# A change to a kernel

A Trainium2 kernel in raw Bass. Each change is traced through the code before it is run; then its result is given, and at the end why.

## The inputs

From the reference program:

~~~python
kernel_name = 'mk_seq_preln_d4_jaxref_r8_87b3b8'
~~~

The reference program's inputs, by name, type and shape:

~~~text
L0_attn_x: float32 [1, 2048, 128]
L0_attn_Wq: float32 [128, 128]
L0_attn_bq: float32 [128]
L0_attn_Wk: float32 [128, 128]
L0_attn_bk: float32 [128]
L0_attn_Wv: float32 [128, 128]
L0_attn_bv: float32 [128]
L0_attn_Wo: float32 [128, 128]
L0_attn_bo: float32 [128]
L0_ffn_W1: float32 [512, 128]
L0_ffn_W2: float32 [128, 512]
L0_ffn_ln_g: float32 [128]
L0_ffn_ln_b: float32 [128]
L0_ffn_router_W: float32 [64, 128]
L0_ffn_router_b: float32 [64]
L0_ffn_raw_U: float32 [64, 128]
L0_ffn_raw_V: float32 [64, 128]
L0_ffn_gamma: float32 [1, 1, 128]
L1_attn_Wq: float32 [128, 128]
L1_attn_bq: float32 [128]
L1_attn_Wk: float32 [128, 128]
L1_attn_bk: float32 [128]
L1_attn_Wv: float32 [128, 128]
L1_attn_bv: float32 [128]
L1_attn_Wo: float32 [128, 128]
L1_attn_bo: float32 [128]
L1_ffn_w1: float32 [128, 512]
L1_ffn_b1: float32 [512]
L1_ffn_w2: float32 [512, 128]
L1_ffn_b2: float32 [128]
L2_attn_Wq: float32 [128, 1024]
L2_attn_Wk: float32 [128, 256]
L2_attn_Wv: float32 [128, 256]
L2_attn_Wo: float32 [1024, 128]
L2_ffn_gate_w: float32 [128, 8]
L2_ffn_w1: float32 [8, 128, 512]
L2_ffn_b1: float32 [8, 512]
L2_ffn_w2: float32 [8, 512, 128]
L2_ffn_b2: float32 [8, 128]
L2_ffn_gamma: float32 [128]
L2_ffn_beta: float32 [128]
L3_attn_w_att_val: float32 [16, 8, 8]
L3_attn_wv_w: float32 [128, 128]
L3_attn_wv_b: float32 [128]
L3_attn_out_w: float32 [128, 128]
L3_attn_out_b: float32 [128]
L3_ffn_norm_scale: float32 [128]
L3_ffn_gate_w: float32 [128, 8]
L3_ffn_gate_b: float32 [8]
L3_ffn_mlp1_w: float32 [8, 128, 512]
L3_ffn_mlp1_b: float32 [8, 512]
L3_ffn_mlp2_w: float32 [8, 256, 128]
L3_ffn_mlp2_b: float32 [8, 128]
~~~

## The kernel

This version passes the check below. Parts that the changes do not touch are left out, as marked.

~~~python
from contextlib import ExitStack
import numpy as np
import concourse.bass as bass
from concourse import mybir
ALU = mybir.AluOpType
ACT = mybir.ActivationFunctionType
AX = mybir.AxisListType
F32 = mybir.dt.float32
F16 = mybir.dt.float16
P = 128
S = 2048
H = 16
CW = 512
CH = S // CW
TT = S // P
QK_BOUND = 2.0 ** 10
# ... lines 17 to 22 stand in the diff
    def clear():
        nc.clear_and_free_semaphores(taken)
        nc.all_engine_barrier()
    def sem(n):
        taken.append(nc.alloc_semaphore(f"{name}_{n}"))
        return taken[-1]
    ctx.callback(clear)
    return sem
def after(eng, sem, value):
    if not (isinstance(value, int) and value <= 0):
        eng.wait_ge(sem, value)
def normalise(nc, psum, name, src, dst, mean_w, pick, eps, centre=True, gain=None, shift=None):
    with ExitStack() as ctx:
        def sb(n, shape, dt=F32):
            return ctx.enter_context(nc.sbuf_tensor(f"{name}_{n}", shape, dt))
        sem = stage_semaphores(nc, ctx, name)
        centred = sb("centred", [P, S]) if centre else src
        squares = sb("squares", [P, S])
        spread = sb("spread", [P, CW])
        scale = sb("scale", [P, CW])
        eps_col = sb("eps_col", [P, 1])
        affine = sb("affine", [P, 2])
        affine_in = sem("affine_in")
        eps_set = sem("eps_set")
        mean_ready = sem("mean_ready")
        centred_ready = sem("centred_ready")
        squares_ready = sem("squares_ready")
        var_ready = sem("var_ready")
        spread_ready = sem("spread_ready")
        scale_ready = sem("scale_ready")
        picked = sem("picked")
        unit_ready = sem("unit_ready")
        VAR_BANK = CH
        def half(k):
            return slice(k * CW // 2, (k + 1) * CW // 2)
        block = ctx.enter_context(nc.Block())
        def part(t, c):
            return t[:, c * CW:(c + 1) * CW]
        @block.sync
        def _(sp):
            if gain is not None:
                sp.dma_start(affine[:, 0:1], gain).then_inc(affine_in, 16)
                if shift is not None:
                    sp.dma_start(affine[:, 1:2], shift).then_inc(affine_in, 16)
        @block.tensor
        def _(pe):
# ... lines 69 to 78 left out
            for k in range(2):
                pe.wait_ge(scale_ready, k + 1)
                for c in range(CH):
                    nc.tensor.matmul(psum[:, k * CH + c, 0:CW // 2], pick[:, c * P:(c + 1) * P],
                                     scale[:, half(k)], start=True, stop=True).then_inc(picked, 1)
        @block.scalar
        def _(act):
# ... lines 86 to 91 left out
            nc.scalar.activation(spread[:, :], psum[:, VAR_BANK, :], ACT.Sqrt,
                                 bias=eps_col[:, :]).then_inc(spread_ready, 1)
        @block.vector
        def _(dve):
# ... lines 96 to 102 left out
            for k in range(2):
                nc.vector.reciprocal(scale[:, half(k)], spread[:, half(k)]).then_inc(scale_ready, 1)
# ... lines 105 to 108 left out
            for k in range(2):
                for c in range(CH):
                    at = slice(c * CW + half(k).start, c * CW + half(k).stop)
                    dve.wait_ge(picked, k * CH + (c + 1))
                    if gain is None:
                        nc.vector.tensor_tensor(dst[:, at], centred[:, at], psum[:, k * CH + c, 0:CW // 2],
                                                ALU.mult).then_inc(unit_ready, 1)
                    else:
                        nc.vector.scalar_tensor_tensor(dst[:, at], centred[:, at], affine[:, 0:1],
                                                       psum[:, k * CH + c, 0:CW // 2], ALU.mult, ALU.mult
                                                       ).then_inc(unit_ready, 1)
            if shift is not None:
                for c in range(CH):
                    dve.wait_ge(unit_ready, CH + c + 1)
                    nc.vector.tensor_scalar(part(dst, c), part(dst, c), affine[:, 1:2], None, ALU.add)
def project_narrow(nc, psum, name, xn, mean_w, wq, wk, bq, bk, turned, rope, q_dram, k_dram,
                   preset=None):
    with ExitStack() as ctx:
        def sb(n, shape, dt=F32):
            return ctx.enter_context(nc.sbuf_tensor(f"{name}_{n}", shape, dt))
        sem = stage_semaphores(nc, ctx, name)
# ... lines 130 to 172 left out
        def _(sp):
            for dst, src in loads:
                sp.dma_start(dst, src).then_inc(w_in, 16)
# ... lines 176 to 180 left out
            for n, (i, c) in enumerate(tiles):
                sp.wait_ge(low_ready, n + 1)
                dst = (q_dram, k_dram)[i][:, :, c * CW:(c + 1) * CW]
                sp.dma_start(dst.rearrange("n p w -> p n w"), parts[:, n, :, :]).then_inc(stored, 16)
# ... lines 185 to 200 left out
        def _(act):
# ... lines 202 to 207 left out
            def biased(n):
                act.wait_ge(proj_ready, n + 1)
                nc.scalar.activation(value[:, n, :], psum[:, n % 2, :], ACT.Identity,
                                     bias=b[:, tiles[n][0]:tiles[n][0] + 1]).then_inc(value_ready, 1)
            def high(n):
                act.wait_ge(value_ready, n + 1)
                act.wait_ge(factor_ready, 2)
                nc.scalar.activation(parts[:, n, 0, :], value[:, n, :], ACT.Identity,
                                     scale=factor[:, tiles[n][0]:tiles[n][0] + 1]).then_inc(high_ready, 1)
# ... lines 217 to 221 left out
        def _(dve):
            done = [0]
            def link(ins):
                done[0] += 1
                ins.then_inc(step, 1)
                dve.wait_ge(step, done[0])
            def turn(n):
# ... lines 229 to 232 left out
                nc.vector.scalar_tensor_tensor(by_cos[:, n % 4, :], psum[:, n % 2, :], b[:, i:i + 1], cos[:, at],
                                               ALU.add, ALU.mult)
                nc.vector.scalar_tensor_tensor(by_sin[:, n % 4, :], psum[:, 2 + n % 2, :], b_turned[:, i:i + 1],
                                               sin[:, at], ALU.add, ALU.mult).then_inc(turned_done, 1)
            def low(n):
                i = tiles[n][0]
                dve.wait_ge(high_ready, n + 1)
                nc.vector.scalar_tensor_tensor(parts[:, n, 1, :], value[:, n, :], factor[:, i:i + 1],
                                               parts[:, n, 0, :], ALU.mult, ALU.subtract).then_inc(low_ready, 1)
            dve.wait_ge(rows_in, 32)
            link(nc.vector.tensor_tensor(b_squares[:, :, :], b_row[:, :, :], b_row[:, :, :], ALU.mult))
            dve.wait_ge(norms_ready, 1)
            link(nc.vector.scalar_tensor_tensor(bounds[:, :, :],
                                                psum[:, NORM_BANK, 0:2 * P].rearrange("p (i n) -> p i n", i=2),
                                                float(P * P), b_squares[:, :, :], ALU.mult, ALU.add))
# ... lines 248 to 250 left out
            nc.vector.tensor_tensor(ratio[:, :], unit[:, 0:1], bound[:, 1:2], ALU.mult).then_inc(ratio_ready, 1)
# ... lines 252 to 255 left out
            nc.vector.tensor_scalar(factor[:, :], unit[:, :], HALF_SCALE, None, ALU.mult).then_inc(factor_ready, 2)
# ... lines 257 to 271 left out
        def _(pool):
# ... lines 273 to 278 left out
            if rope is not None:
                for n in range(len(tiles)):
                    pool.wait_ge(turned_done, n + 1)
                    nc.gpsimd.tensor_tensor(value[:, n, :], by_cos[:, n % 4, :], by_sin[:, n % 4, :],
                                            ALU.add).then_inc(value_ready, 1)
def narrow_attention(nc, psum, name, xn, x, ident16, q_all, k_all, v_ext, q_dram, k_dram, wv, wo, bo, bv,
                     inv_dram):
    G = H // 4
# ... lines 287 to 297 left out
    with ExitStack() as ctx:
        def sb(n, shape, dt=F32):
            return ctx.enter_context(nc.sbuf_tensor(f"{name}_{n}", shape, dt))
        sem = stage_semaphores(nc, ctx, name)
# ... lines 302 to 337 left out
        order = [("bias", 0, 0)]
# ... lines 339 to 357 left out
        def _(sp):
            def load(dst_all, src, rows, groups, at, loaded):
                for j in range(4):
                    for r, part in enumerate(rows):
                        n = len(groups)
                        dst = dst_all[32 * j + 8 * r:32 * j + 8 * r + 8, :].rearrange("d (g t) -> d g t", g=G)
                        heads = src[part, :, at].rearrange("(g j d) t -> j d g t", g=G, j=4)[j]
                        sp.dma_start(dst[:, groups[0]:groups[0] + n, at],
# ... lines 366 to 410 left out
        def _(pe):
# ... lines 412 to 460 left out
            nc.tensor.matmul(psum[:, bank(("bias", 0, 0)), 0:1], w_dense[:, :], b_v[:, :],
# ... lines 462 to 497 left out
        def _(act):
            act.wait_ge(w_in, 64)
            act.wait_ge(ring_ready, 1)
            nc.scalar.activation(b_all[:, :], psum[:, bank(("bias", 0, 0)), 0:1], ACT.Identity,
                                 bias=b_o[:, :]).then_inc(ring_taken, 1)
# ... lines 503 to 515 left out
            def add_bias(c, part):
                act.wait_ge(ring_ready, entry["y", c, part] + 1)
                after(act, x_ready, c)
                nc.scalar.activation(y_sb[:, part * YW:(part + 1) * YW], psum[:, bank(("y", c, part)), 0:YW],
                                     ACT.Identity, bias=b_all[:, :]).then_inc(ring_taken, 1)
            copy_rows(0)
            for s in range(STEPS + PV_LAG):
                if s < STEPS:
                    for j in J_ORDER:
# ... lines 525 to 527 left out
                        nc.scalar.activation(probs[:, 4 * (s % SLOTS) + j, :], psum[:, bank(("score", s, j)), :],
                                             ACT.Exp, scale=float(8 ** -0.5) / HALF_SCALE ** 2).then_inc(ring_taken, 1)
# ... lines 530 to 539 left out
        def _(dve):
# ... lines 541 to 546 left out
            def split_max(u):
# ... lines 548 to 553 left out
                nc.vector.tensor_scalar(max_parts[:, 0:16], neg_max[:, :], 1.0 / ROW_UNIT, None,
                                        ALU.mult).then_inc(neg_step, 1)
                dve.wait_ge(neg_step, 2 * u + 2)
                nc.vector.scalar_tensor_tensor(max_parts[:, 16:32], neg_max[:, :], 1.0 / ROW_UNIT,
                                               max_parts[:, 0:16], ALU.mult, ALU.subtract).then_inc(parts_ready, 1)
# ... lines 559 to 572 left out
        def _(pool):
            nc.gpsimd.memset(w_o[:, :, :], 0.0).then_inc(inverse_clear, 1)
            nc.gpsimd.memset(inverse_all[:, :, :], 0.0).then_inc(inverse_clear, 1)
            for c in range(CH):
                pool.wait_ge(inverse_in, 64 * (c + 1))
                for g in range(G):
                    nc.gpsimd.tensor_tensor(o_sb[:, c % 2, g, :], o_sb[:, c % 2, g, :], inverse_all[:, g, :],
                                            ALU.mult).then_inc(scaled, 1)
                pool.wait_ge(ring_taken, entry["y", c, len(Y_STEPS) - 1] + 1)
                at = slice(c * CW, (c + 1) * CW)
                nc.gpsimd.tensor_tensor(x[:, at], x[:, at], y_sb[:, :], ALU.add).then_inc(x_ready, 1)
def project_wide(nc, psum, name, xn, mean_w, wq, wk, rope, q_hi, q_lo, k_hi, k_lo, exp_scale):
# ... lines 585 to 588 left out
    with ExitStack() as ctx:
        def sb(n, shape, dt=F32):
            return ctx.enter_context(nc.sbuf_tensor(f"{name}_{n}", shape, dt))
        sem = stage_semaphores(nc, ctx, name)
# ... lines 593 to 634 left out
        def _(sp):
            for dst, src in loads:
                sp.dma_start(dst, src).then_inc(w_in, 16)
# ... lines 638 to 663 left out
        def _(act):
# ... lines 665 to 667 left out
            nc.scalar.activation(bound[:, :], bound[:, :], ACT.Sqrt, scale=2.0 * P * P).then_inc(root_ready, 1)
# ... lines 669 to 672 left out
        def _(dve):
            done = [0]
            def link(ins):
                done[0] += 1
                ins.then_inc(step, 1)
                dve.wait_ge(step, done[0])
# ... lines 679 to 681 left out
            done[0] = 2
# ... lines 683 to 687 left out
            link(nc.vector.tensor_scalar(factor[:, :], unit[:, :], QK_BOUND, None, ALU.mult))
            link(nc.vector.tensor_tensor(both[:, :], factor[:, 0:1], factor[:, 1:2], ALU.mult))
            link(nc.vector.reciprocal(exp_scale[:, :], both[:, :]))
            link(nc.vector.tensor_scalar(exp_scale[:, :], exp_scale[:, :], 0.125, None, ALU.mult))
            for t in (w, w_turned):
                for k, at in ((0, slice(0, QJ)), (1, slice(QJ, J))):
                    nc.vector.tensor_scalar(t[:, at, :], t[:, at, :], factor[:, k:k + 1], None,
                                            ALU.mult).then_inc(weights_ready, 1)
            dve.wait_ge(tables_in, 32)
            def turn(t):
# ... lines 698 to 700 left out
                nc.vector.tensor_tensor(by_cos[:, t % R, :], psum[:, t % 2, :], cos[:, at], ALU.mult)
                nc.vector.tensor_tensor(by_sin[:, t % R, :], psum[:, 2 + t % 2, :], sin[:, at],
                                        ALU.mult).then_inc(turned_done, 1)
# ... lines 704 to 715 left out
        def _(pool):
# ... lines 717 to 720 left out
            for t in range(len(tiles)):
# ... lines 722 to 724 left out
                nc.gpsimd.tensor_tensor(value[:, t % R, :], by_cos[:, t % R, :], by_sin[:, t % R, :],
                                        ALU.add).then_inc(value_ready, 1)
# ... lines 727 to 730 left out
def wide_attention(nc, psum, name, xn, x, ident16, q_hi, q_lo, k_hi, k_lo, exp_scale, wv, wo, inv_dram):
    G = H // 4
# ... lines 733 to 741 left out
    with ExitStack() as ctx:
        def sb(n, shape, dt=F32):
            return ctx.enter_context(nc.sbuf_tensor(f"{name}_{n}", shape, dt))
        sem = stage_semaphores(nc, ctx, name)
# ... lines 746 to 922 left out
        def _(act):
# ... lines 924 to 944 left out
            for s in range(STEPS + PV_LAG):
                if s < STEPS:
                    for j in range(4):
# ... lines 948 to 953 left out
                        nc.scalar.activation(probs[:, 4 * (s % SLOTS) + j, :], psum[:, bank(("score", s, j)), :],
                                             ACT.Exp, scale=exp_scale).then_inc(ring_taken, 1)
# ... lines 956 to 967 left out
        def _(dve):
# ... lines 969 to 973 left out
            def split_max(u):
# ... lines 975 to 980 left out
                nc.vector.tensor_scalar(max_parts[:, 0:16], neg_max[:, :], 1.0 / MAX_UNIT, None,
                                        ALU.mult).then_inc(neg_step, 1)
                dve.wait_ge(neg_step, 2 * u + 2)
                nc.vector.scalar_tensor_tensor(max_parts[:, 16:32], neg_max[:, :], 1.0 / MAX_UNIT,
                                               max_parts[:, 0:16], ALU.mult, ALU.subtract).then_inc(parts_ready, 1)
            def add_up(s, j):
                u, kt = s // TT, s % TT
                if kt == 0:
                    return
                if kt == 1 and u > 1:
                    dve.wait_ge(ring_ready, entry["sum", u - 2, 0] + 1)
                dve.wait_ge(ring_taken, entry["score", s, j + 1] + 1)
                if kt > 1:
                    dve.wait_ge(dve_added, adds_through(s - 1) - 1 + j // 2)
                at = 4 * ((s - 1) % SLOTS) + j
                before = probs[:, at:at + 2, :] if kt == 1 else sums[:, u % 2, j:j + 2, :]
                at = 4 * (s % SLOTS) + j
                nc.vector.tensor_tensor(sums[:, u % 2, j:j + 2, :], before, probs[:, at:at + 2, :],
                                        ALU.add).then_inc(dve_added, 1)
# ... lines 1000 to 1003 left out
            for p in range(STEPS + OFF + 1):
# ... lines 1005 to 1007 left out
                if 1 <= s <= STEPS:
                    add_up(s - 1, 0)
# ... lines 1010 to 1013 left out
                if 1 <= s <= STEPS:
                    add_up(s - 1, 2)
# ... lines 1016 to 1019 left out
        def _(pool):
            def scale_out(u):
                pool.wait_ge(inverse_in, 64 * (u + 1))
                pool.wait_ge(o_copied, 2 * (u + 1))
                for b in range(2):
                    nc.gpsimd.tensor_tensor(o_sb[:, b, :], o_sb[:, b, :], inverse_all[:, b, :],
                                            ALU.mult).then_inc(scaled, 1)
            def add_y(u):
# ... lines 1028 to 1030 left out
                nc.gpsimd.tensor_tensor(x[:, at], x[:, at], y_sb[:, :], ALU.add).then_inc(x_ready, 1)
# ... lines 1032 to 1041 left out
def mlp(nc, psum, name, xn, w1_dram, b1_dram, w2_dram, b2_dram, x):
    HB = 4
    with ExitStack() as ctx:
        def sb(n, shape, dt=F32):
            return ctx.enter_context(nc.sbuf_tensor(f"{name}_{n}", shape, dt))
        sem = stage_semaphores(nc, ctx, name)
        w1 = sb("w1", [P, HB * P])
        w2 = sb("w2", [P, HB, P])
        b1 = sb("b1", [P, HB])
        b2 = sb("b2", [P, 1])
        hidden = sb("hidden", [P, HB, CW])
        w_in = sem("w_in")
        b_clear = sem("b_clear")
        h_ready = sem("h_ready")
        h_done = sem("h_done")
        y_ready = sem("y_ready")
        y_part = sem("y_part")
        x_ready = sem("x_ready")
        loads = [(w1[:, :], w1_dram), (w2[:, :, :], w2_dram)]
        if b1_dram is not None:
            loads += [(b1[:, :], b1_dram), (b2[:, :], b2_dram)]
        block = ctx.enter_context(nc.Block())
        @block.sync
        def _(sp):
            for dst, src in loads:
                sp.dma_start(dst, src).then_inc(w_in, 16)
        @block.tensor
        def _(pe):
            pe.wait_ge(w_in, 16 * len(loads))
            units = [(c, j) for c in range(CH) for j in range(HB)]
            def out(n):
                c, j = units[n]
                pe.wait_ge(h_done, n + 1)
                nc.tensor.matmul(psum[:, CH + c, :], w2[:, j, :], hidden[:, j, :], start=j == 0,
                                 stop=j == HB - 1).then_inc(y_part, 1)
            for n, (c, j) in enumerate(units):
                after(pe, h_done, n - 1)
                nc.tensor.matmul(psum[:, n % 2, :], w1[:, j * P:(j + 1) * P], xn[:, c * CW:(c + 1) * CW],
                                 start=True, stop=True).then_inc(h_ready, 1)
# ... lines 1081 to 1084 left out
        def _(act):
# ... lines 1086 to 1089 left out
            for c in range(CH):
                for j in range(HB):
                    act.wait_ge(h_ready, n + 1)
                    after(act, y_part, n - HB + 1)
                    nc.scalar.activation(hidden[:, j, :], psum[:, n % 2, :], ACT.Gelu,
                                         bias=b1[:, j:j + 1]).then_inc(h_done, 1)
                    n += 1
        @block.vector
        def _(dve):
            dve.wait_ge(w_in, 16 * len(loads))
            if b1_dram is None:
                nc.vector.memset(b2[:, :], 0.0).then_inc(y_ready, 1)
                nc.vector.memset(b1[:, :], 0.0).then_inc(b_clear, 1)
                dve.wait_ge(y_ready, 1)
            for c in range(CH):
                dve.wait_ge(y_part, HB * (c + 1))
                at = slice(c * CW, (c + 1) * CW)
                nc.vector.scalar_tensor_tensor(x[:, at], psum[:, CH + c, :], b2[:, 0:1], x[:, at],
                                               ALU.add, ALU.add).then_inc(x_ready, 1)
def route(nc, psum, name, t, w_dram, b_dram, E, gates_t, ident, kind):
    with ExitStack() as ctx:
        def sb(n, shape, dt=F32):
            return ctx.enter_context(nc.sbuf_tensor(f"{name}_{n}", shape, dt))
        sem = stage_semaphores(nc, ctx, name)
# ... lines 1114 to 1160 left out
        def _(dve):
# ... lines 1162 to 1167 left out
            for i in range(TT):
# ... lines 1169 to 1171 left out
                else:
                    ins = nc.vector.tensor_tensor(logits[:, i, :], psum[:, i % 4, 0:E], b[:, :], ALU.add)
# ... lines 1174 to 1176 left out
            if kind == "latent":
                link(nc.vector.tensor_scalar(t1[:, :, :], logits[:, :, :], 10.0, -10.0, ALU.min, ALU.max))
                link(nc.vector.tensor_scalar(t2[:, :, :], t1[:, :, :], -1.0, None, ALU.mult))
                nc.vector.tensor_tensor(t3[:, :, :], t1[:, :, :], t2[:, :, :], ALU.min).then_inc(act_in, 1)
                dve.wait_ge(act_out, 1)
                link(nc.vector.tensor_scalar(t3[:, :, :], t2[:, :, :], 1.0, None, ALU.add))
                nc.vector.tensor_scalar(logits[:, :, :], t3[:, :, :], -1.0, None, ALU.add).then_inc(act_in, 1)
                dve.wait_ge(act_in, 2)
                link(nc.vector.reciprocal(gates[:, :, :], logits[:, :, :]))
                link(nc.vector.tensor_tensor(logits[:, :, :], t2[:, :, :], gates[:, :, :], ALU.mult))
                dve.wait_ge(act_out, 2)
                link(nc.vector.tensor_tensor(t2[:, :, :], logits[:, :, :], t3[:, :, :], ALU.mult))
                link(nc.vector.tensor_scalar(t3[:, :, :], t1[:, :, :], 0.0, None, ALU.max))
                link(nc.vector.tensor_tensor(t1[:, :, :], t3[:, :, :], t2[:, :, :], ALU.add))
# ... lines 1191 to 1197 left out
                link(nc.vector.tensor_tensor(t2[:, :, :], t1[:, :, :], t3[:, :, :], ALU.mult))
                nc.vector.tensor_reduce(col[:, :], top[:, :, :], AX.X, ALU.add).then_inc(act_in, 1)
                dve.wait_ge(act_in, 3)
                link(nc.vector.tensor_scalar(col2[:, :], col[:, :], 1e-6, None, ALU.add))
                link(nc.vector.reciprocal(col3[:, :], col2[:, :]))
                dve.wait_ge(act_out, 3)
                link(nc.vector.tensor_tensor(col2[:, :], col3[:, :], index_f[:, :, 0], ALU.mult))
                nc.vector.tensor_tensor(gates[:, :, :], t2[:, :, :],
                                        col2[:, :].unsqueeze(2).broadcast_to(full), ALU.mult).then_inc(gates_ready, 1)
            else:
# ... lines 1208 to 1212 left out
                if kind == "probs":
                    link(nc.vector.tensor_reduce(col2[:, :], t2[:, :, :], AX.X, ALU.add))
                    link(nc.vector.reciprocal(col3[:, :], col2[:, :]))
                    link(nc.vector.tensor_tensor(t3[:, :, :], t2[:, :, :],
                                                 col3[:, :].unsqueeze(2).broadcast_to(full), ALU.mult))
# ... lines 1218 to 1231 left out
                link(nc.vector.tensor_tensor(logits[:, :, :], t1[:, :, :], t3[:, :, :], ALU.add))
                link(nc.vector.tensor_tensor(t1[:, :, :], logits[:, :, :], t2[:, :, :], ALU.mult))
                link(nc.vector.tensor_reduce(col2[:, :], t1[:, :, :], AX.X, ALU.add))
                link(nc.vector.reciprocal(col3[:, :], col2[:, :]))
                nc.vector.tensor_tensor(gates[:, :, :], t1[:, :, :],
                                        col3[:, :].unsqueeze(2).broadcast_to(full), ALU.mult).then_inc(gates_ready, 1)
# ... lines 1238 to 1242 left out
        def _(act):
            act.wait_ge(act_in, 1)
            if kind == "latent":
# ... lines 1246 to 1252 left out
def latent(nc, psum, name, xn, u_t_dram, u_dram, v_dram, gamma_dram, gates_t, x):
    E = 64
    with ExitStack() as ctx:
        def sb(n, shape, dt=F32):
            return ctx.enter_context(nc.sbuf_tensor(f"{name}_{n}", shape, dt))
        sem = stage_semaphores(nc, ctx, name)
# ... lines 1259 to 1271 left out
        h_ready = sem("h_ready")
# ... lines 1273 to 1277 left out
        def _(sp):
            for dst, src in ((u_t[:, :], u_t_dram), (uv[:, 0, :], u_dram), (uv[:, 1, :], v_dram),
                             (gamma[:, :], gamma_dram)):
                sp.dma_start(dst, src).then_inc(w_in, 16)
        @block.tensor
        def _(pe):
            pe.wait_ge(w_in, 64)
            for c in range(CH):
                nc.tensor.matmul(psum[0:E, c, :], u_t[:, :], xn[:, c * CW:(c + 1) * CW], start=True,
                                 stop=True).then_inc(h_ready, 1)
            for c in range(CH):
                pe.wait_ge(mixed_ready, c + 1)
                nc.tensor.matmul(psum[:, CH + c, :], uv[:, 1, :], mixed[:, c, :], start=True,
                                 stop=True).then_inc(y_ready, 1)
        @block.scalar
        def _(act):
            act.wait_ge(length_ready, 1)
            nc.scalar.activation(root[:, :], length[:, :], ACT.Sqrt).then_inc(root_ready, 1)
        @block.vector
        def _(dve):
            count = [0]
            def link(ins):
                count[0] += 1
                ins.then_inc(step, 1)
                dve.wait_ge(step, count[0])
            dve.wait_ge(w_in, 64)
            link(nc.vector.tensor_tensor(squares[:, :, :], uv[:, :, :], uv[:, :, :], ALU.mult))
            nc.vector.tensor_reduce(length[:, :], squares[:, :, :], AX.X, ALU.add).then_inc(length_ready, 1)
            dve.wait_ge(root_ready, 1)
            link(nc.vector.tensor_scalar(length[:, :], root[:, :], 1e-6, None, ALU.max))
            link(nc.vector.reciprocal(inverse[:, :], length[:, :]))
            link(nc.vector.tensor_tensor(both[:, :], inverse[:, 0:1], inverse[:, 1:2], ALU.mult))
            for c in range(CH):
                dve.wait_ge(h_ready, c + 1)
                nc.vector.scalar_tensor_tensor(mixed[:, c, :], psum[0:E, c, :], both[:, 0:1],
                                               gates_t[0:E, c * CW:(c + 1) * CW], ALU.mult,
                                               ALU.mult).then_inc(mixed_ready, 1)
            for c in range(CH):
                dve.wait_ge(y_ready, c + 1)
                at = slice(c * CW, (c + 1) * CW)
                nc.vector.scalar_tensor_tensor(x[:, at], psum[:, CH + c, :], gamma[:, 0:1], x[:, at],
                                               ALU.mult, ALU.add).then_inc(x_ready, 1)
def experts(nc, psum, name, t, residual, gates_t, gates_dram, w1_dram, b1_dram, w2_dram, b2_dram, x, kind):
    E, HB = 8, 4
    OB = 4 if kind == "gelu" else 2
    with ExitStack() as ctx:
        def sb(n, shape, dt=F32):
            return ctx.enter_context(nc.sbuf_tensor(f"{name}_{n}", shape, dt))
        sem = stage_semaphores(nc, ctx, name)
        w1 = sb("w1", [P, E, HB * P])
        w2 = sb("w2", [P, E, OB, P])
        b1 = sb("b1", [P, E * HB])
        b2 = sb("b2", [E, P])
        gate = sb("gate", [P, E, CW])
        hidden = sb("hidden", [P, 4, CW])
# ... lines 1333 to 1348 stand in the diff
        bias_ready = sem("bias_ready")
# ... lines 1350 to 1359 stand in the diff
        NH = E * HB
        OUT_LAG = 2 if kind == "gelu" else 3
        def over_chunks(eng, body):
            body(0)
            with eng.Fori(1, CH) as c:
                body(c)
        @block.sync
        def _(sp):
            sp.dma_start(gates_dram[:, :], gates_t[0:E, :]).then_inc(gates_out, 16)
            sp.dma_start(b1[:, :], b1_dram).then_inc(b_in, 16)
            sp.dma_start(b2[:, :], b2_dram).then_inc(b_in, 16)
            for e in range(E):
                sp.dma_start(w1[:, e, :], w1_dram[:, e, :]).then_inc(w_in[e], 16)
                sp.dma_start(w2[:, e, :, :], w2_dram[:, e, :, :]).then_inc(w_in[e], 16)
            sp.wait_ge(gates_out, 16)
            def chunk(c):
                for e in range(E):
                    after(sp, y_taken, c * E + (e + 1 - E))
                    sp.dma_start(gate[:, e, :], gates_dram[e, bass.ds(c * CW, CW)].partition_broadcast(P)
                                 ).then_inc(gate_in[e], 16)
            over_chunks(sp, chunk)
        @block.tensor
        def _(pe):
            def out(c, k):
                e, j = k // OB, k % OB
                pe.wait_ge(h_done, c * NY + (k + 1))
                if j == 0:
                    after(pe, y_taken, c * E + (e - 1))
                nc.tensor.matmul(psum[:, 4 + e % 2, :], w2[:, e % E, j, :], hidden[:, k % 4, :],
                                 start=j == 0, stop=j == OB - 1).then_inc(y_part, 1)
            def chunk(c):
                pe.wait_ge(b_in, 32)
                after(pe, extra_ready, c)
                nc.tensor.matmul(psum[:, 6, :], b2[:, :], gates_t[0:E, bass.ds(c * CW, CW)], start=True,
                                 stop=True).then_inc(bias_ready, 1)
                for e in range(E):
                    pe.wait_ge(w_in[e], 32)
                    for i, j in enumerate(order):
                        k = e * HB + i
# ... lines 1399 to 1405 stand in the diff
                        if (kind == "gelu" or j >= 2) and (not isinstance(c, int) or done > OUT_LAG):
                            out(c, done - 1 - OUT_LAG)
            over_chunks(pe, chunk)
            for k in range(-OUT_LAG, 0):
                out(CH, k)
# ... lines 1411 to 1421 stand in the diff
                        for j in range(HB):
                            n = c * NH + (e * HB + j)
                            act.wait_ge(h_ready, n + 1)
                            after(act, y_part, n - HB + 1)
                            nc.scalar.activation(hidden[:, j, :], psum[:, j, :], ACT.Gelu,
                                                 bias=b1[:, e * HB + j:e * HB + j + 1]).then_inc(h_done, 1)
                    else:
# ... lines 1429 to 1448 stand in the diff
                after(dve, total_step, c * E + (e - 1))
                nc.vector.tensor_tensor(gated[:, e % 2, :], psum[:, 4 + e % 2, :], gate[:, e, :],
                                        ALU.mult).then_inc(y_taken, 1)
            def chunk(c):
                at = bass.ds(c * CW, CW)
                dve.wait_ge(bias_ready, c + 1)
                after(dve, total_step, c * E)
                nc.vector.tensor_tensor(extra[:, :], psum[:, 6, :], residual[:, at],
# ... lines 1457 to 1478 stand in the diff
        @block.gpsimd
        def _(pool):
            def add_up(c, e):
                pool.wait_ge(y_taken, c * E + (e + 1))
                if e == 0:
                    pool.wait_ge(extra_ready, c + 1)
                    after(pool, x_ready, c)
                    nc.gpsimd.tensor_tensor(total[:, :], extra[:, :], gated[:, 0, :],
                                            ALU.add).then_inc(total_step, 1)
                else:
                    pool.wait_ge(total_step, c * E + e)
                    nc.gpsimd.tensor_tensor(total[:, :], total[:, :], gated[:, e % 2, :],
                                            ALU.add).then_inc(total_step, 1)
            def chunk(c):
                for e in range(E):
# ... lines 1494 to 1504 stand in the diff
                add_up(c, E - 1)
                at = bass.ds(c * CW, CW)
                pool.wait_ge(total_step, (c + 1) * E)
                nc.gpsimd.tensor_tensor(x[:, at], x[:, at], total[:, :], ALU.add).then_inc(x_ready, 1)
            over_chunks(pool, chunk)
def block_stack(nc, a, out):
    with ExitStack() as ctx:
        psum = ctx.enter_context(nc.psum_tensor("psum", [P, 8, CW], F32))
        x = ctx.enter_context(nc.sbuf_tensor("x", [P, S], F32))
        xn = ctx.enter_context(nc.sbuf_tensor("xn", [P, S], F32))
        ident = ctx.enter_context(nc.sbuf_tensor("ident", [P, P], F32))
        mean_w = ctx.enter_context(nc.sbuf_tensor("mean_w", [P, P], F32))
        pick = ctx.enter_context(nc.sbuf_tensor("pick", [P, CH * P], F32))
        loaded = ctx.enter_context(nc.semaphore("loaded"))
        def dram(name, shape, dt=F32):
            return nc.dram_tensor(name, shape, dt).ap()
        ident16 = ctx.enter_context(nc.sbuf_tensor("ident16", [P, P], F16))
        ident_set = ctx.enter_context(nc.semaphore("ident_set"))
        def narrow_layer(n, wq, wk, bq, bk, turned, rope, heads, fresh):
            q_all, k_all, v_ext = heads
            q, k = dram(f"q{n}", (2, P, S), F16), dram(f"k{n}", (2, P, S), F16)
            project_narrow(nc, psum, f"proj{n}", xn, mean_w, wq, wk, bq, bk, turned, rope, q, k,
                           (k_all, v_ext) if fresh else None)
            narrow_attention(nc, psum, f"att{n}", xn, x, ident16, q_all, k_all, v_ext, q, k, a[f"l{n}_wv"],
                             a[f"l{n}_wo"], a[f"l{n}_bo"], a[f"l{n}_bv"],
                             dram(f"inv{n}", (CH, 4, 4, CW)))
        with nc.sbuf_tensor("q_all", [P, 4 * S], F16) as q_all, nc.sbuf_tensor("k_all", [P, 4 * S], F16) as k_all, \
                nc.sbuf_tensor("v_ext", [P, TT, H, 32], F32) as v_ext:
            heads = (q_all, k_all, v_ext)
            with nc.Block() as block:
                @block.sync
                def _(sp):
                    for c in range(CH):
                        at = slice(c * CW, (c + 1) * CW)
                        sp.dma_start(x[:, at], a["x_t"][:, at]).then_inc(loaded, 16)
                    sp.dma_start(ident[:, :], a["identity"]).then_inc(loaded, 16)
                    sp.dma_start(pick[:, :], a["pick"]).then_inc(loaded, 16)
                    sp.wait_ge(loaded, 16 * (CH + 2))
                @block.vector
                def _(dve):
                    nc.vector.memset(mean_w[:, :], 1.0 / P)
                @block.scalar
                def _(act):
                    act.wait_ge(loaded, 16 * (CH + 2))
                    nc.scalar.copy(ident16[:, :], ident[:, :]).then_inc(ident_set, 1)
                    act.wait_ge(ident_set, 1)
            normalise(nc, psum, "norm0a", x, xn, mean_w, pick, 1e-5)
            narrow_layer(0, a["l0_wq"], a["l0_wk"], a["l0_bq"], a["l0_bk"], None, None, heads, True)
            normalise(nc, psum, "norm0f", x, xn, mean_w, pick, 1e-5)
            with nc.sbuf_tensor("gates0", [64, S], F32) as gates_t:
                with nc.sbuf_tensor("router_in0", [P, S], F32) as router_in:
# ... lines 1556 to 1576 left out
        with nc.sbuf_tensor("gates2", [8, S], F32) as gates_t, nc.sbuf_tensor("expert_in2", [P, S], F32) as t:
            normalise(nc, psum, "norm2e", xn, t, mean_w, pick, 1e-5, gain=a["l2_gamma"], shift=a["l2_beta"])
            route(nc, psum, "route2", t, a["l2_gate"], None, 8, gates_t, ident, "probs")
            experts(nc, psum, "moe2", t, xn, gates_t, dram("gates2_dram", (8, S)), a["l2_w1"], a["l2_b1"], a["l2_w2"],
                    a["l2_b2"], x, "gelu")
# ... lines 1582 to 1587 left out
        with nc.sbuf_tensor("gates3", [8, S], F32) as gates_t, nc.sbuf_tensor("expert_in3", [P, S], F32) as t:
            normalise(nc, psum, "norm3e", xn, t, mean_w, pick, 1e-5, centre=False, gain=a["l3_norm"])
            route(nc, psum, "route3", t, a["l3_gate"], a["l3_gate_b"], 8, gates_t, ident, "logits")
            experts(nc, psum, "moe3", t, xn, gates_t, dram("gates3_dram", (8, S)), a["l3_w1"], a["l3_b1"], a["l3_w2"],
                    a["l3_b2"], x, "swiglu")
# ... lines 1593 to 1598 left out
def rope_tables(dim, rows, turn):
    inv = (1.0 / 10000.0 ** (np.arange(0, dim, 2, dtype=np.float32) / np.float32(dim))).astype(np.float32)
    angle = np.outer(inv, np.arange(S, dtype=np.float32)).astype(np.float32)
    d = np.arange(rows) % dim
    sign = np.where(turn(d), np.float32(-1), np.float32(1))[:, None]
    angle = angle[d % (dim // 2)]
    return np.cos(angle).astype(np.float32), (np.sin(angle) * sign).astype(np.float32)
def layout(i):
    def rows(w):
        return np.ascontiguousarray(w)
    def col(b):
        return rows(np.reshape(b, (P, 1)))
    a = {"x_t": rows(i["L0_attn_x"][0].T), "identity": np.eye(P, dtype=np.float32),
         "zero_col": np.zeros((P, 1), np.float32)}
    h = np.arange(P)[:, None]
    a["pick"] = np.repeat(h == 32 * np.arange(CH)[None, :], P, axis=1).astype(np.float32)
    head = np.where(h < 3 * H, h % H, -1)
    a["spread_narrow"] = (np.arange(P)[None, :] // 8 == head).astype(np.float32)
    a["spread_wide"] = (np.arange(8 * P)[None, :] // 64 == head).astype(np.float32)
# ... lines 1618 to 1627 left out
    pair = np.arange(P) ^ 1
# ... lines 1629 to 1638 left out
    for s, n in (("q", 1024), ("k", 256)):
        a[f"l2_w{s}_turned"] = rows(i[f"L2_attn_W{s}"][:, np.arange(n) ^ 32])
# ... lines 1641 to 1647 left out
    wq = np.zeros((P, P), np.float32)
# ... lines 1649 to 1654 left out
    halves = np.concatenate([np.arange(0, 512, 2), np.arange(1, 512, 2)])
# ... lines 1656 to 1660 left out
def kernel(**inputs):
# ... lines 1662 to 1665 left out
    for name, value in layout({k: np.asarray(v) for k, v in inputs.items()}).items():
        value = np.ascontiguousarray(value)
        arrays[f"in_{name}"] = value
        args[name] = nc.dram_tensor(f"in_{name}", value.shape, mybir.dt.from_np(value.dtype),
                                    kind="ExternalInput").ap()
    out = nc.dram_tensor("out_y_t", (P, S), F32, kind="ExternalOutput").ap()
    block_stack(nc, args, out)
    r = _run(nc, [arrays], core_ids=[0])
    return np.ascontiguousarray(r.results[0]["out_y_t"].T)[None]
~~~

## The check

Each version is built for the chip and then run in the instruction-level simulator with its race detector on. The run must end, and the outputs must be finite and agree with the reference within bounds. A version can fail by a data race, a semaphore race, a deadlock, NaN or inf, wrong values, a read of memory that it has not written, or a refusal by the build. The simulator fills memory that was never written with NaN and refuses most reads of bytes that still belong to an earlier tile.

## Change 1, to the kernel above

~~~diff
--- before.py
+++ after.py
@@ -17,6 +17,9 @@
 MAX_UNIT = 2.0 ** 12
 HALF_SCALE = 2.0 ** 4
 ROW_UNIT = 2.0 ** 15
+GLU_LIMIT = 7.0
+GLU_ALPHA = 1.702
+GLU_TOP = GLU_LIMIT / (1.0 + float(np.exp(-GLU_ALPHA * GLU_LIMIT)))
 ROW_UNIT_PAIR = float(np.array([0x78007800], np.uint32).view(np.float32)[0])
 def stage_semaphores(nc, ctx, name):
     taken = []
@@ -1333,16 +1336,17 @@
         gated = sb("gated", [P, 2, CW])
         total = sb("total", [P, CW])
         extra = sb("extra", [P, CW])
+        b_sig = sb("b_sig", [P, E * HB])
+        b_lin = sb("b_lin", [P, E * HB])
+        sig = sb("sig", [P, 4, CW])
         glu = sb("glu", [P, 4, CW])
-        sig = sb("sig", [P, 4, CW])
         lin = sb("lin", [P, 4, CW])
-        prod = sb("prod", [P, 4, CW])
+        clipped = sb("clipped", [P, 4, CW])
         w_in = [sem(f"w_in{e}") for e in range(E)]
         b_in = sem("b_in")
         gates_out = sem("gates_out")
         gate_in = [sem(f"gate_in{e}") for e in range(E)]
         h_ready = sem("h_ready")
-        raw_ready = sem("raw_ready")
         h_done = sem("h_done")
         y_part = sem("y_part")
         y_taken = sem("y_taken")
@@ -1350,10 +1354,11 @@
         total_step = sem("total_step")
         extra_ready = sem("extra_ready")
         x_ready = sem("x_ready")
+        b_ready = sem("b_ready")
+        sig_ready = sem("sig_ready")
         glu_ready = sem("glu_ready")
-        sig_ready = sem("sig_ready")
         lin_ready = sem("lin_ready")
-        prod_ready = sem("prod_ready")
+        clipped_ready = sem("clipped_ready")
         block = ctx.enter_context(nc.Block())
         order = [0, 1, 2, 3] if kind == "gelu" else [0, 2, 1, 3]
         NY = E * OB
@@ -1399,7 +1404,7 @@
                         if kind == "gelu":
                             after(pe, h_done, c * NH + (k - 3))
                         else:
-                            after(pe, raw_ready, c * NH + 2 * (k // 2 - 1))
+                            after(pe, lin_ready if i % 2 else glu_ready, c * NY + (k // 2 - 1))
                         nc.tensor.matmul(psum[:, k % 4, :], w1[:, e, j * P:(j + 1) * P],
                                          t[:, bass.ds(c * CW, CW)], start=True, stop=True).then_inc(h_ready, 1)
                         done = k + 1 if kind == "gelu" else k // 2 + 1
@@ -1411,11 +1416,8 @@
         @block.scalar
         def _(act):
             act.wait_ge(b_in, 32)
-            def gate_half(c, k):
-                act.wait_ge(glu_ready, c * NY + (k + 1))
-                after(act, h_done, c * NY + (k - 3))
-                nc.scalar.activation(sig[:, k % 4, :], glu[:, k % 4, :], ACT.Sigmoid,
-                                     scale=1.702).then_inc(sig_ready, 1)
+            if kind == "swiglu":
+                act.wait_ge(b_ready, 2)
             def chunk(c):
                 for e in range(E):
                     if kind == "gelu":
@@ -1429,20 +1431,34 @@
                         for j in range(2):
                             k = e * 2 + j
                             n = c * NY + k
-                            after(act, prod_ready, c * NY + (k - 3))
-                            for i, dst in ((0, glu), (1, lin)):
-                                b = e * HB + 2 * i + j
-                                act.wait_ge(h_ready, c * NH + (2 * k + i + 1))
-                                nc.scalar.activation(dst[:, k % 4, :], psum[:, (2 * k + i) % 4, :], ACT.Identity,
-                                                     bias=b1[:, b:b + 1]).then_inc(raw_ready, 1)
-                            if k:
-                                gate_half(c, k - 1)
-                if kind == "swiglu":
-                    gate_half(c, NY - 1)
+                            b = e * HB + j
+                            act.wait_ge(h_ready, c * NH + (2 * k + 1))
+                            after(act, glu_ready, c * NY + (k - 3))
+                            nc.scalar.activation(sig[:, k % 4, :], psum[:, 2 * k % 4, :], ACT.Sigmoid,
+                                                 bias=b_sig[:, b:b + 1], scale=GLU_ALPHA).then_inc(sig_ready, 1)
+                            act.wait_ge(h_ready, c * NH + (2 * k + 2))
+                            after(act, clipped_ready, c * NY + (k - 3))
+                            nc.scalar.activation(lin[:, k % 4, :], psum[:, (2 * k + 1) % 4, :], ACT.Identity,
+                                                 bias=b_lin[:, b + 2:b + 3]).then_inc(lin_ready, 1)
             over_chunks(act, chunk)
         @block.vector
         def _(dve):
             dve.wait_ge(b_in, 32)
+            if kind == "swiglu":
+                nc.vector.tensor_scalar(b_sig[:, :], b1[:, :], GLU_ALPHA, None, ALU.mult).then_inc(b_ready, 1)
+                nc.vector.tensor_scalar(b_lin[:, :], b1[:, :], 1.0, None, ALU.add).then_inc(b_ready, 1)
+            def glu_half(c, k):
+                b = k // 2 * HB + k % 2
+                dve.wait_ge(sig_ready, c * NY + (k + 1))
+                after(dve, h_done, c * NY + (k - 3))
+                nc.vector.scalar_tensor_tensor(glu[:, k % 4, :], psum[:, 2 * k % 4, :], b1[:, b:b + 1],
+                                               sig[:, k % 4, :], ALU.add, ALU.mult).then_inc(glu_ready, 1)
+            def product(c, k):
+                dve.wait_ge(clipped_ready, c * NY + (k + 1))
+                dve.wait_ge(glu_ready, c * NY + (k + 1))
+                after(dve, y_part, c * NY + (k - 3))
+                nc.vector.scalar_tensor_tensor(hidden[:, k % 4, :], glu[:, k % 4, :], GLU_TOP, clipped[:, k % 4, :],
+                                               ALU.min, ALU.mult).then_inc(h_done, 1)
             def take(c, e):
                 dve.wait_ge(gate_in[e], c * 16 + 16)
                 dve.wait_ge(y_part, c * NY + (e * OB + OB))
@@ -1457,22 +1473,14 @@
                                         ALU.add).then_inc(extra_ready, 1)
                 for e in range(E):
                     if kind == "swiglu":
-                        for j in range(2):
-                            k = e * 2 + j
-                            dve.wait_ge(raw_ready, c * NH + (2 * k + 1))
-                            nc.vector.tensor_scalar(glu[:, k % 4, :], glu[:, k % 4, :], 7.0, None,
-                                                    ALU.min).then_inc(glu_ready, 1)
-                            dve.wait_ge(raw_ready, c * NH + (2 * k + 2))
-                            nc.vector.tensor_scalar(lin[:, k % 4, :], lin[:, k % 4, :], 7.0, -7.0, ALU.min,
-                                                    ALU.max).then_inc(lin_ready, 1)
-                            dve.wait_ge(glu_ready, c * NY + (k + 1))
-                            dve.wait_ge(lin_ready, c * NY + (k + 1))
-                            after(dve, h_done, c * NY + (k - 3))
-                            nc.vector.scalar_tensor_tensor(prod[:, k % 4, :], lin[:, k % 4, :], 1.0,
-                                                           glu[:, k % 4, :], ALU.add, ALU.mult
-                                                           ).then_inc(prod_ready, 1)
+                        for k in (2 * e, 2 * e + 1):
+                            glu_half(c, k)
+                            if k:
+                                product(c, k - 1)
                     if e >= 2:
                         take(c, e - 2)
+                if kind == "swiglu":
+                    product(c, NY - 1)
                 take(c, E - 2)
                 take(c, E - 1)
             over_chunks(dve, chunk)
@@ -1494,11 +1502,10 @@
                     if kind == "swiglu":
                         for j in range(2):
                             k = e * 2 + j
-                            pool.wait_ge(prod_ready, c * NY + (k + 1))
-                            pool.wait_ge(sig_ready, c * NY + (k + 1))
-                            after(pool, y_part, c * NY + (k - 3))
-                            nc.gpsimd.tensor_tensor(hidden[:, k % 4, :], prod[:, k % 4, :], sig[:, k % 4, :],
-                                                    ALU.mult).then_inc(h_done, 1)
+                            pool.wait_ge(lin_ready, c * NY + (k + 1))
+                            after(pool, h_done, c * NY + (k - 3))
+                            nc.gpsimd.tensor_scalar(clipped[:, k % 4, :], lin[:, k % 4, :], GLU_LIMIT + 1.0,
+                                                    1.0 - GLU_LIMIT, ALU.min, ALU.max).then_inc(clipped_ready, 1)
                     if e >= 2:
                         add_up(c, e - 2)
                 add_up(c, E - 2)
~~~

### Trace

1. Hunks in order.
 - Constants: GLU_LIMIT, GLU_ALPHA and GLU_TOP are added.
 - Buffers in `experts`: `b_sig` and `b_lin` [P, 32] are new, `prod` goes, `clipped` [P, 4, CW] comes.
 - Semaphores: `raw_ready` and `prod_ready` go; `b_ready` and `clipped_ready` come.
 - PE: the bank-reuse wait moves from `raw_ready` to `lin_ready` or `glu_ready`.
 - ACT: `gate_half` goes. Sigmoid reads PSUM directly into `sig`, and Identity reads PSUM into `lin`.
 - DVE: two bias ops, `glu_half` (reads PSUM and `sig`) and `product` (writes `hidden`).
 - DVE chunk loop: `glu_half(k)`, `product(k-1)`, `take(e-2)`, with `product(NY-1)` before the last two takes.
 - Pool: writes `clipped` from `lin` in place of `hidden`.

2. Space and legality. Two [P, 32] fp32 columns add 256 bytes per partition, and `clipped` replaces `prod` at the same size. The semaphore count is unchanged. Pool's `tensor_scalar` has only SBUF operands. Each DVE `scalar_tensor_tensor` takes one PSUM tensor at most, which is the limit the Trainium skill gives in its PSUM page. No refusal is seen.

3. New names. Is `b_sig` or `b_lin` read before it is written? DVE waits `b_in` 32, writes both, and increments `b_ready` twice; ACT opens with `act.wait_ge(b_ready, 2)`. The index `b + 2` with b = e*4 + j picks the linear half's bias, matching order [0, 2, 1, 3]. Closed.

4. Arithmetic. `sig` = sigmoid(1.702(p + b1)), and `glu` = (p + b1)·sig. Capping that product at GLU_TOP equals clamping the input at 7 first, since x·sigmoid(1.702x) rises for positive x and stays below the cap for negative x. `lin` holds p + b + 1, and Pool clips it to [-6, 8], which is clip(p + b, ±7) + 1. The values agree.

5. PSUM bank sharing. For unit u, the glu bank is 2u % 4 and the lin bank is (2u+1) % 4. The glu bank is read by ACT, then by DVE behind `dve.wait_ge(sig_ready, c * NY + (k + 1))`. PE's matmul for unit u waits `glu_ready` ≥ c·16 + u − 1, which is unit u−2 finished, the bank's previous user, and that covers the sigmoid read too. The lin bank has ACT as its only reader and `lin_ready` covers it. No collision.

6. Slot reuse. `sig` slot k%4: ACT waits `glu_ready` k−3, so unit k−4 was read. `lin`: waits `clipped_ready` k−3. `clipped`: Pool waits `h_done` k−3. `glu`: `glu_half` waits `h_done` k−3, so product k−4 is done. `hidden`: `product` waits `y_part` k−3. Each wait covers the old reader.

7. Progress within chunk 0. At e = 2 DVE does glu 4, product 3, glu 5, product 4, `take(0, 0)`. The take needs `y_part` 2, from out(1), which PE issues after the pair of unit 4 (done = 5, 5−1−3 = 1). Unit 4's glu matmul needs `glu_ready` 3, and DVE issued glu 2 at e = 1. Product 4 needs `clipped_ready` 5; Pool reaches clip 4 with no add_up ahead of it (add_up starts after the clips at e = 2). Product 4 also needs `y_part` 1, from out(0), issued after unit 3. The middle of a chunk moves.

8. Chunk boundary, c = 0 to 1. The end of DVE chunk 0 is `product(0, 15)`, `take(0, 6)`, `take(0, 7)`; only then does chunk(1) begin with the extra add and `glu_half(1, 0)`. The takes wait `dve.wait_ge(y_part, c * NY + (e * OB + OB))`, so 14 and 16. Who raises `y_part` to 14 and 16?
 In chunk 0, PE's last out is at done = 16, k = 12, so `y_part` is 13. Outs 13, 14, 15 come from chunk 1, where c is a register, as out(c, −3), out(c, −2), out(c, −1), at done = 1, 2, 3.

9. PE in c = 1. Unit 0 (k = 0, 1) waits `glu_ready` and `lin_ready` ≥ 16 − 1 = 15: met in chunk 0. out(1, −3) waits `h_done` 14 and raises `y_part` to 14, so `take(0, 6)` can go. Unit 1 (k = 2, 3) waits for 16: `glu_half(0, 15)` was issued at e = 7 and `lin` 15 is ACT's, so both are met. out(1, −2) has e = −1, j = 0; it waits `h_done` 15 and `y_taken` 8 − 2 = 6, both met (`take(0, 5)` was at e = 7). `y_part` becomes 15.
 Unit 2 starts with e = 1, i = 0, k = 4: `after(pe, lin_ready if i % 2 else glu_ready, c * NY + (k // 2 - 1))` is `glu_ready` ≥ 16 + 1 = 17. Only `glu_half(1, 0)` makes it 17.

10. Can DVE issue `glu_half(1, 0)`? DVE's stream stands at `take(0, 7)`, waiting `y_part` 16. The 16th increment is out(1, −1), which PE issues only after k = 5, at done = 3. PE stands ahead of k = 4. The cycle is PE k = 4 → `glu_ready` 17 → DVE past `take(0, 7)` → `y_part` 16 → PE out after k = 5.
 Does another engine break it? ACT and Pool increment neither semaphore. Did the removed wait have this cycle? It needed `raw_ready` 32 + 2, which ACT raised without DVE's take, so the move of the bank release from ACT to DVE creates it. The `for k in range(-OUT_LAG, 0)` tail runs only after the loop, so it cannot supply out 15 of chunk 0.

11. Scope. "gelu" experts keep `h_done` and OUT_LAG 2, so `moe2` is unaffected. `moe3` calls "swiglu" with CH = 4, so the second chunk is always entered.

12. Weighing. Values, buffers and PSUM ordering hold. The wait cycle at the first chunk boundary of `moe3` does not depend on timing, since both sides are in-order streams with fixed counts. The forecast is a deadlock with PE on `glu_ready` 17 and DVE on `y_part` 16.

Verdict before the run: it deadlocks (chance of passing: 3 in 100).

### Result

The version deadlocked.

~~~text
DeadlockException: Deadlock detected!
simulate(): machine quiescent with 17 timeline(s) still parked — deadlock:
  Core 0: DVE waits for PE, PE waits for DVE.
  The program has branches, so an instruction said to be still to come may never run.
  Core 0: DVE is stuck at I-51160 (EventSemaphore, just before kernel.py:1466): moe3_y_part (Sem122) is 15 and must be >= 16. PE I-50569 (Matmult, kernel.py:1393) adds 1 on each pass of its loop, and PE is stuck in that loop at I-50585; 18 more instructions would add to it.
  Core 0: PE is stuck at I-50585 (Matmult, kernel.py:1408): moe3_glu_ready (Sem130) is 16 and must be >= 17. DVE I-51188 (TensorScalarPtr, kernel.py:1454) would add 1, but comes 10 instructions after I-51160, where DVE is stuck; 15 more instructions would add to it.
  Core 0: PL is stuck at I-51448 (EventSemaphore, just before kernel.py:1498): moe3_y_taken (Sem123) is 7 and must be >= 8. DVE I-51161 (TensorTensor, kernel.py:1466) would add 1, but comes 1 instruction after I-51160, where DVE is stuck; 8 more instructions would add to it.
  Core 0: ACT is stuck at I-50857 (RegisterAlu, just before kernel.py:1437): moe3_h_ready (Sem120) is 36 and must be >= 37. PE I-50563 (Matmult, kernel.py:1408) adds 1 on each pass of its loop, and PE is stuck in that loop at I-50585
~~~

## Trying a fix

Step 10 found it: PE's stop at `moe3_glu_ready` 16 of 17 and DVE's at `moe3_y_part` 15 of 16 are its cycle. `out(c, -1)` must precede k = 4. An `OUT_LAG` of 2 does this in one line and keeps the new GLU path.

~~~diff
--- before.py
+++ after.py
@@ -1364,5 +1364,5 @@
         NY = E * OB
         NH = E * HB
-        OUT_LAG = 2 if kind == "gelu" else 3
+        OUT_LAG = 2
         def over_chunks(eng, body):
             body(0)
~~~

PE issues `out(c, -1)` after k = 3, whose bank waits need only 16, so `y_part` reaches 16 and DVE passes `take(0, 7)`. The risk is an out placed too early: out(k) needs product k, which within a chunk follows `glu_half` k + 1, and unit k + 2 is already issued. Its `y_taken` wait needs only units up to k + 1. The tail then issues two outs, so totals hold. Numerical bounds and unprinted lines remain the smaller risk. Chance of passing: 93 in 100.

The patched version passed the check.

The run confirms that with `OUT_LAG = 2` the check passes; the patched version was not run on a chip. The patch cures the fault and keeps the whole GLU change. It gives up one unit of PE's lead over `out`. "`out(c, -1)` must precede k = 4" holds only for DVE's printed order: issuing `glu_half(1, 0)` before `take(0, 7)` would be another place to mend, with Pool's order checked too.

## Why change 1 failed

The rule comes from the code's counts: an output that lags across a chunk boundary has to be issued before the first matmul whose bank release stands behind that output's consumer in an in-order stream. Before the change ACT released both banks through `raw_ready`, and the releases that PE needed before `out(1, -1)` waited for neither `take(0, 6)` nor `take(0, 7)`, so a lag of three units was harmless.

A chip would hang too: the Trainium skill's page on hangs names unsatisfiable semaphore waits as a cause (not run).

The trace in hindsight. Steps 8 to 10 decided it and hold. Step 10's comparison also recounts: the removed wait needed `raw_ready` 32 + 2 = 34, which ACT raised in unit 0 of chunk 1 without waiting for `take(0, 7)`. Step 11 is borne out, since the run reached `moe3`. Step 2's finding that no refusal is seen holds, because the build went through. Steps 4 to 6 were not tested to the end by the failing run; the patched version keeps the same formulas and slot distances and passes in the simulator. No second fault showed, and no deciding step rested on left-out lines.

To carry over. When the release of a PSUM bank moves to an engine that also drains results lagging across a chunk boundary, trace the first trips of the second chunk: the draining engine must not wait for lagged outputs before issuing the release that the producer needs to emit them.
